# A change to a kernel

A Trainium2 kernel in raw Bass. Each change is traced through the code before it is run; then its result is given, and at the end why.

## The inputs

The reference program's inputs, by name, type and shape:

~~~text
L0_attn_x: float32 [4, 2048, 512]
L0_attn_norm_w: float32 [512]
L0_attn_W_in: float32 [512, 2048]
L0_attn_conv_w: float32 [1024, 1, 4]
L0_attn_conv_b: float32 [1024]
L0_attn_W_x: float32 [1024, 33]
L0_attn_w_dt: float32 [1024]
L0_attn_b_dt: float32 [1024]
L0_attn_A_log: float32 [1024, 16]
L0_attn_D_param: float32 [1024]
L0_attn_W_out: float32 [1024, 512]
L0_ffn_weight: float32 [512, 512]
L0_ffn_bias: float32 [512]
~~~

## The kernel

This version passes the check below. Parts that the changes do not touch are left out, as marked.

~~~python
from contextlib import ExitStack
import concourse.bass as bass
from concourse import mybir
B_SZ, T_LEN, DM, DI, NS, DCONV = 4, 2048, 512, 1024, 16, 4
P = 128
BT = 512
BLOCKS = B_SZ * T_LEN // BT
TILES = BT // P
KM = DM // P
CH = DI // P
NP = 1 + 2 * NS
PAIRS = NS // 2
SLOTS = CH * PAIRS
UNITS = 2 * SLOTS
RING = 4
PRODS = 8
SKIPS = 4
QB = 32
NQ = DM // QB
FP6_MAX = 7.5
LN_EPS, RMS_EPS, Q_EPS = 1e-5, 1e-6, 1e-30
GRID_MAGIC = 1.5 * 2.0 ** 20
EXPONENT = 0x7F800000
AHEAD = -10
X_LOAD, X_STATS, X_RSTD, X_QUANT, X_TRANS, X_EVAC, X_FFN, X_RES, X_RSTD2, X_NORM2, X_SUM, X_STORE, X_TRANS2, X_EVAC2 = (
    AHEAD + i for i in (0, 2, 3, 4, 8, 9, 10, 12, 13, 14, 15, 16, 16, 17))
PRE_STEP = 7
IN_SLOT = [28, 30, 32, 36, 40, 44, 46, 48, 34, 38, 42, 50, 52, 54, 56, 58]
IN_TURN = [sorted(IN_SLOT).index(m) for m in IN_SLOT]
SILU_SLOT = [37, 37, 41, 41, 49, 49, 53, 53]
Z_SILU_SLOT = [5, 5, 15, 15, 23, 23, 31, 31]
PROJ_SLOT = [45, 46, 47, 48, 51, 52, 54, 55]
W_SLOT = (0, 28)
PARAM_SLOT, DT_SLOT = 56, 58
Y_LOAD, Y_OUT, Y_RES, Y_RSTD, Y_QUANT, Y_TRANS, Y_EVAC, Y_FFN, Y_LAST, Y_STORE = (
    5, 3, 7, 8, 12, 16, 17, 17, 19, 20)
POST_STEP = 8
OUT_PARTS = 2
DT_ADD_SLOT, U_SLOT = 60, 61
PAIR_SLOT = [8, 20] + [m for m in range(28, 61) if m % PAIRS in (0, 2, 3, 4)]
GATE = 3
SHARED = 4
(STATS, MOMENTS, NORMED, ABSMAX, SCALE, RSCALE, SCALED, EXPS, MAGIC, ROUND1, ROUND2) = range(1, 12)
PRE_DVE = ROUND2
RESIDUAL2, STATS2, MOMENTS2, NORMED2, RMSED = range(1, 6)
MID_DVE = RMSED
POST_DVE = 1 + ROUND2
VAR_EPS, RSTD, BIASED, DEQUANT = range(1, 5)
FFN_POOL = DEQUANT
VAR_EPS2, RSTD2, VAR_RMS, RSTD_RMS, SUMMED = range(1, 6)
MID_POOL = SUMMED
CONV_STEPS = 5
SP_STEPS = 4
def pre_fills():
    f = []
    for j in range(TILES):
        f += [(PRE_STEP * j + X_TRANS, "trans", j), (PRE_STEP * j + X_FFN, "ffn", j),
              (PRE_STEP * j + X_TRANS2, "trans2", j)]
    for c in range(CH):
        f += [(IN_SLOT[c], "x", c), (IN_SLOT[CH + c], "z", c)]
    return sorted(f)
class Ffn:
    def __init__(self, sb, sem, name):
        f32 = mybir.dt.float32
        self.x = [sb(f"{name}_x{i}", [P, DM], f32) for i in range(2)]
        self.l = sb(f"{name}_l", [P, DM], f32)
        self.q = sb(f"{name}_q", [P, DM], f32)
        self.qT = sb(f"{name}_qT", [P, KM, P], f32)
        self.stats = sb(f"{name}_stats", [P, 6], f32)
        self.mv = sb(f"{name}_mv", [P, 2], f32)
        self.ve = sb(f"{name}_ve", [P, 1], f32)
        self.rstd = sb(f"{name}_rstd", [P, 1], f32)
        self.amax = sb(f"{name}_amax", [P, NQ], f32)
# ... lines 74 to 79 left out
        self.ffn = sem(f"{name}_ffn_out")
        self.bank = None
class SecondNorm:
    def __init__(self, sb, sem, x, xn):
        f32 = mybir.dt.float32
        self.x, self.xn = x, xn
        self.stats = sb("mid_stats", [P, 6], f32)
        self.mv = sb("mid_mv", [P, 2], f32)
        self.ve = sb("mid_ve", [P, 1], f32)
        self.rstd = sb("mid_rstd", [P, 1], f32)
        self.rrms = sb("mid_rrms", [P, 1], f32)
        self.dve = sem("mid_dve")
        self.pool = sem("mid_pool")
def build(nc, x_d, norm_w_d, w_in_d, conv_w_d, conv_b_d, w_x_d, w_dt_d, b_dt_d, a_log_d, d_d, w_out_d,
          ffn_w_d, ffn_b_d, out_d):
    f32, u32 = mybir.dt.float32, mybir.dt.uint32
    ALU, ACT, AX = mybir.AluOpType, mybir.ActivationFunctionType, mybir.AxisListType
    ctx = ExitStack()
    with ctx:
        def sb(name, shape, dt=f32):
            return ctx.enter_context(nc.sbuf_tensor(name, shape, dt))
        def sem(name):
            return ctx.enter_context(nc.semaphore(name))
        params_d = nc.dram_tensor("params_d", [NP, BT], f32, kind="Internal").ap()
        skip_d = nc.dram_tensor("skip_d", [SKIPS, TILES, P, DM], f32, kind="Internal").ap()
# ... lines 105 to 116 left out
        minus_half = sb("minus_half", [P, 1])
        b_all = sb("b_all", [P, NS, BT])
        c_all = sb("c_all", [P, NS, BT])
        xc_shared = sb("xc_shared", [P, SHARED, BT])
        xc_own = [sb(f"xc_own{i}", [P, CH - SHARED, BT]) for i in range(2)]
        zs = [sb(f"zs{i}", [P, CH, BT]) for i in range(2)]
        dt_raw = sb("dt_raw", [P, BT])
        dt = sb("dt", [P, 2, BT])
        dt_pos = sb("dt_pos", [P, BT])
        u = sb("u", [P, 2, BT])
        bx = sb("bx", [P, 2, 2, BT])
        prod = sb("prod", [P, PRODS, BT])
        state = sb("state", [P, CH * NS])
        states = sb("states", [P, B_SZ, CH * NS])
        w_in = [sb(f"w_in{i}", [P, KM, P]) for i in range(2)]
        xnT = sb("xnT", [P, KM, BT])
        conv_in = sb("conv_in", [P, BT + DCONV - 1])
        tail = sb("tail", [P, CH, DCONV - 1])
        tails = sb("tails", [P, B_SZ, CH * (DCONV - 1)])
        pre, post = Ffn(sb, sem, "pre"), Ffn(sb, sem, "post")
        mid = SecondNorm(sb, sem, x=w_in[1][:, :, :].rearrange("p k c -> p (k c)"), xn=conv_in[:, DCONV - 1:])
        params = pre.qT[:, :, :].rearrange("p k c -> p (k c)")[0:NP, :]
        hs = ctx.enter_context(nc.psum_tensor("hs", [P, RING, BT], f32))
        ys = ctx.enter_context(nc.psum_tensor("ys", [P, 2, BT], f32))
        pre.bank = ctx.enter_context(nc.psum_tensor("pre_bank", [P, BT], f32))
        post.bank = ctx.enter_context(nc.psum_tensor("post_bank", [P, BT], f32))
# ... lines 143 to 145 left out
        w_in_loaded = [sem(f"w_in_loaded{i}") for i in range(2)]
        params_stored = sem("params_stored")
        dt_raw_loaded = sem("dt_raw_loaded")
        b_loaded = [sem(f"b_loaded{q}") for q in range(PAIRS)]
        c_loaded = [sem(f"c_loaded{q}") for q in range(PAIRS)]
        skip_stored = sem("skip_stored")
        skip_loaded = [sem(f"skip_loaded{i}") for i in range(2)]
        out_stored = [sem(f"out_stored{i}") for i in range(2)]
        ident_made = sem("ident_made")
        pool_consts = sem("pool_consts")
        set_dve = sem("set_dve")
        set_act = sem("set_act")
        set_pe = sem("set_pe")
        waits_passed = {e.engine: sem(f"waits_passed_{n}")
                        for n, e in (("sp", nc.sync), ("pool", nc.gpsimd), ("dve", nc.vector))}
        trans2 = sem("normed_transposed")
        xnT_ready = sem("xnT_ready")
        in_proj = sem("in_proj")
        proj = sem("ssm_proj")
        conv_in_ready = sem("conv_in_ready")
        conv_dve = sem("conv_dve")
        tail_swap = sem("tail_swap")
        xc_ready = sem("xc_ready")
        z_evacuated = sem("z_evacuated")
        zs_ready = sem("zs_ready")
        params_ready = sem("params_ready")
        softplus = sem("softplus")
        dt_ready = sem("dt_ready")
        u_ready = sem("u_ready")
        decay_ready = sem("decay_ready")
        bx_ready = sem("bx_ready")
        scanned = sem("scanned")
        state_kept = sem("state_kept")
        state_swap = sem("state_swap")
        prod_ready = sem("prod_ready")
        pair_added = sem("pair_added")
        summed = sem("summed")
        gate_dve = sem("gate_dve")
        out_proj = sem("out_proj")
        post_last = sem("post_last")
        fills = pre_fills()
        def wait(eng, s, value):
            if isinstance(value, int) and value <= 0:
                return
            eng.wait_ge(s, value)
        def wait_by_itself(eng, s, value):
            if isinstance(value, int) and value <= 0:
                return
            eng.wait_ge(s, value)
            eng.sem_inc(waits_passed[eng.engine], 1)
        def tile_starting(m, first, step):
            j, r = divmod(m - first, step)
            return j if r == 0 and 0 <= j < TILES else None
        def xc(par, c):
            return xc_shared[:, c, :] if c < SHARED else xc_own[par][:, c - SHARED, :]
        def xc_free(g, c):
            return (g - (1 if c < SHARED else 2) * CH + 1) * 2
        def per_block(x):
            return x[:, :].rearrange("p (n q) -> p n q", q=QB)
        def spread(s):
            return s[:, :].rearrange("p (n o) -> p n o", o=1).to_broadcast((P, NQ, QB))
        def walk(eng, slot):
            def whole(b, par, scan=True, pre_on=True, ahead_on=True, post_on=True, first=0):
                for m in range(first, SLOTS):
                    slot(b, par, m, scan, pre_on, ahead_on, post_on)
            whole(-2, 0, scan=False, pre_on=False, post_on=False, first=SLOTS + AHEAD)
            whole(-1, 1, scan=False, post_on=False)
            whole(0, 0, post_on=False)
            whole(1, 1)
            with eng.Fori(0, (BLOCKS - 4) // 2) as pair:
                for half in range(2):
                    whole(pair * 2 + (2 + half), half)
            whole(BLOCKS - 2, 0, ahead_on=False)
            whole(BLOCKS - 1, 1, pre_on=False, ahead_on=False)
            whole(BLOCKS, 0, scan=False, pre_on=False, ahead_on=False)
        def pre_parts(b, par, m, pre_on, ahead_on):
            if pre_on:
                yield b + 1, 1 - par, m
            if ahead_on and m - SLOTS >= AHEAD:
                yield b + 2, par, m - SLOTS
        block = ctx.enter_context(nc.Block())
        @block.sync
        def _(sp):
# ... lines 229 to 241 left out
            def pre_part(nb, par, m):
                j = tile_starting(m, X_LOAD, PRE_STEP)
                if j is not None:
                    wait_by_itself(sp, mid.dve, (nb * TILES + j - 2) * MID_DVE + RESIDUAL2)
                    sp.dma_start(pre.x[j % 2][:, :], x_d[nb, j * P:(j + 1) * P, :]).then_inc(x_loaded[j % 2], 16)
                j = tile_starting(m, X_STORE, PRE_STEP)
                if j is not None:
                    t = nb * TILES + j
                    wait_by_itself(sp, mid.pool, t * MID_POOL + SUMMED)
                    wait_by_itself(sp, skip_loaded[j % 2], (nb - 2) * (TILES // 2) * 16)
                    sp.dma_start(skip_d[nb % SKIPS, j], pre.l[:, :]).then_inc(skip_stored, 16)
                for f in range(2 * CH):
                    if m == (W_SLOT[f] if f < 2 else sorted(IN_SLOT)[f - 2] + 2):
                        if f == 1:
                            wait_by_itself(sp, mid.pool, (nb + 1) * TILES * MID_POOL)
                            wait_by_itself(sp, mid.dve, (nb + 1) * TILES * MID_DVE)
                        wait_by_itself(sp, in_proj, nb * 2 * CH + f - 1)
                        sp.dma_start(w_in[f % 2][:, :, :], w_in_d[IN_TURN.index(f)]).then_inc(w_in_loaded[f % 2], 16)
                if m == PARAM_SLOT:
                    wait_by_itself(sp, params_ready, nb + 1)
                    for q in range(PAIRS):
                        wait_by_itself(sp, c_loaded[q], nb * 16)
                        wait_by_itself(sp, b_loaded[q], nb * 16)
                    sp.dma_start(params_d, params).then_inc(params_stored, 16)
                    wait_by_itself(sp, params_stored, (nb + 1) * 16)
                    wait_by_itself(sp, softplus, (nb * CH - 1) * SP_STEPS + 2)
                    sp.dma_start(dt_raw[:, :], params_d[0:1, :].to_broadcast((P, BT))).then_inc(dt_raw_loaded, 16)
                for q in range(PAIRS):
                    if m == PARAM_SLOT + max(q, 1):
                        wait_by_itself(sp, bx_ready, nb * SLOTS - PAIRS + q + 1)
                        sp.dma_start(b_all[:, 2 * q:2 * q + 2, :], pair_of_rows(1, q)).then_inc(b_loaded[q], 16)
                    if m == PARAM_SLOT + 2 + q:
                        c_load(nb, q)
            def pair_of_rows(first, q):
                return params_d[first + 2 * q:first + 2 * q + 2, :].rearrange("(o a) t -> o a t", o=1)\
                    .to_broadcast((P, 2, BT))
            def c_load(b, q):
                wait_by_itself(sp, prod_ready, b * UNITS - NS + 2 * q + 2)
                sp.dma_start(c_all[:, 2 * q:2 * q + 2, :], pair_of_rows(1 + NS, q)).then_inc(c_loaded[q], 16)
            def post_part(pb, par, m):
                j = tile_starting(m, Y_LOAD, POST_STEP)
                if j is not None:
                    t = pb * TILES + j
                    wait_by_itself(sp, skip_stored, (t + 1) * 16)
                    wait_by_itself(sp, out_stored[j % 2], (pb * (TILES // 2) + j // 2) * 16)
                    sp.dma_start(post.x[j % 2][:, :], skip_d[pb % SKIPS, j]).then_inc(skip_loaded[j % 2], 16)
                j = tile_starting(m, Y_STORE, POST_STEP)
                if j is not None:
                    wait_by_itself(sp, post_last, pb * TILES + j + 1)
                    sp.dma_start(out_d[pb, j * P:(j + 1) * P, :], post.x[j % 2][:, :]).then_inc(out_stored[j % 2], 16)
            def slot(b, par, m, scan, pre_on, ahead_on, post_on):
                if scan and m + SLOTS - PARAM_SLOT - 2 < PAIRS:
                    c_load(b, m + SLOTS - PARAM_SLOT - 2)
                for part in pre_parts(b, par, m, pre_on, ahead_on):
                    pre_part(*part)
                if post_on:
                    post_part(b - 1, 1 - par, m)
# ... lines 299 to 302 left out
        def _(pool):
            pool.memset(ident[:, :], 0.0).then_inc(ident_made, 1)
            pool.wait_ge(ident_made, 1)
            pool.affine_select(out=ident[:, :], in_=ident[:, :], compare_op=ALU.not_equal, fill=1.0,
                               base=0, pattern=[[-1, P]], channel_multiplier=1).then_inc(ident_made, 1)
            pool.memset(minus_half[:, :], -0.5).then_inc(pool_consts, 1)
            pool.wait_ge(consts_loaded, 10 * 16)
            pool.tensor_scalar(half_bias[:, :], half_bias[:, :], 0.5, None, ALU.mult).then_inc(pool_consts, 1)
            pool.wait_ge(pool_consts, 2)
            def inverse_root(f, steps, t, first, scale, eps, out, moments):
                wait_by_itself(pool, f.dve, moments)
                wait_by_itself(pool, f.pool, t * steps + first - 1)
                pool.tensor_scalar(f.ve[:, :], f.mv[:, 1:2], scale, eps, ALU.mult, ALU.add).then_inc(f.pool, 1)
                pool.wait_ge(f.pool, t * steps + first)
                pool.tensor_tensor(out[:, :], f.ve[:, :], minus_half[:, :], ALU.pow).then_inc(f.pool, 1)
            def add_bias(f, normed, x):
                pool.wait_ge(f.dve, normed)
                pool.tensor_add(x[:, :], x[:, :], half_bias[:, :]).then_inc(f.pool, 1)
            def dequantise(f, rounded):
                pool.wait_ge(f.dve, rounded)
                pool.tensor_tensor(per_block(f.q), per_block(f.q), spread(f.s), ALU.mult).then_inc(f.pool, 1)
            def add_dt(g, p):
                pool.wait_ge(softplus, (g + 1) * SP_STEPS)
                pool.tensor_tensor(dt[:, p, :], dt[:, p, :], dt_pos[:, :], ALU.add).then_inc(dt_ready, 1)
            def make_u(g, p, x):
                wait(pool, dt_ready, g + 1)
                wait(pool, xc_ready, g + 1)
                wait(pool, bx_ready, (g - 1) * PAIRS)
                pool.tensor_tensor(u[:, p, :], dt[:, p, :], x, ALU.mult).then_inc(u_ready, 1)
            def next_pair(b, m):
                k, q = divmod((m + 1) % SLOTS, PAIRS)
                n2 = b * SLOTS + m + 1
                if q == 0:
                    pool.wait_ge(u_ready, b * CH + (m + 1) // PAIRS + 1)
                if k == 0:
                    pool.wait_ge(b_loaded[q], (b + 1 + (m + 1) // SLOTS) * 16)
                wait(pool, scanned, 2 * n2 - 2)
                pool.tensor_tensor(bx[:, (m + 1) % 2, :, :],
                                   u[:, k % 2, :].rearrange("p (o t) -> p o t", o=1).to_broadcast((P, 2, BT)),
                                   b_all[:, 2 * q:2 * q + 2, :], ALU.mult).then_inc(bx_ready, 1)
            def pre_part(nb, par, m):
                j = tile_starting(m, X_RSTD, PRE_STEP)
                if j is not None:
                    t = nb * TILES + j
                    inverse_root(pre, FFN_POOL, t, VAR_EPS, 1.0, LN_EPS, pre.rstd, t * PRE_DVE + MOMENTS)
                j = tile_starting(m, X_QUANT + 1, PRE_STEP)
                if j is not None:
                    add_bias(pre, (nb * TILES + j) * PRE_DVE + NORMED, pre.x[j % 2])
                j = tile_starting(m, X_QUANT + 3, PRE_STEP)
                if j is not None:
                    dequantise(pre, (nb * TILES + j) * PRE_DVE + ROUND2)
                j = tile_starting(m, X_RSTD2, PRE_STEP)
                if j is not None:
                    t = nb * TILES + j
                    moments = t * MID_DVE + MOMENTS2
                    inverse_root(mid, MID_POOL, t, VAR_EPS2, 1.0, LN_EPS, mid.rstd, moments)
                    inverse_root(mid, MID_POOL, t, VAR_RMS, 1.0 + RMS_EPS, RMS_EPS * LN_EPS, mid.rrms, moments)
                j = tile_starting(m, X_SUM, PRE_STEP)
                if j is not None:
                    t = nb * TILES + j
                    pool.wait_ge(mid.dve, t * MID_DVE + NORMED2)
                    pool.tensor_add(pre.l[:, :], pre.l[:, :], mid.x[:, :]).then_inc(mid.pool, 1)
                if m == DT_ADD_SLOT:
                    add_dt(nb * CH, 0)
                if m == U_SLOT:
                    make_u(nb * CH, 0, xc(par, 0))
            def post_part(pb, m):
                j = tile_starting(m, Y_RSTD, POST_STEP)
                if j is not None:
                    t = pb * TILES + j
                    inverse_root(post, FFN_POOL, t, VAR_EPS, 1.0, LN_EPS, post.rstd, t * POST_DVE + 1 + MOMENTS)
                j = tile_starting(m, Y_QUANT + 1, POST_STEP)
                if j is not None:
                    add_bias(post, (pb * TILES + j) * POST_DVE + 1 + NORMED, post.x[j % 2])
                j = tile_starting(m, Y_QUANT + 3, POST_STEP)
                if j is not None:
                    dequantise(post, (pb * TILES + j) * POST_DVE + 1 + ROUND2)
            def slot(b, par, m, scan, pre_on, ahead_on, post_on):
                if scan and m < SLOTS - 1 or pre_on and m == SLOTS - 1:
                    next_pair(b, m)
                if scan and m in PAIR_SLOT:
                    unit = 2 * m - 3
                    pool.wait_ge(prod_ready, b * UNITS + unit + 2)
                    pool.tensor_add(prod[:, unit % PRODS, :], prod[:, unit % PRODS, :],
                                    prod[:, (unit + 1) % PRODS, :]).then_inc(pair_added, 1)
                k, q = divmod(m, PAIRS)
                if scan and q == 5 and k < CH - 1:
                    add_dt(b * CH + k + 1, (k + 1) % 2)
                if scan and q == 6 and k < CH - 1:
                    make_u(b * CH + k + 1, (k + 1) % 2, xc(par, k + 1))
                for part in pre_parts(b, par, m, pre_on, ahead_on):
                    pre_part(*part)
                if post_on:
                    post_part(b - 1, m)
            walk(pool, slot)
        @block.scalar
        def _(act):
            act.wait_ge(consts_loaded, 10 * 16)
            act.preload_act_table_set(EXP_LN)
            act.activation(neg_a[:, :, :], neg_a[:, :, :], ACT.Exp).then_inc(set_act, 1)
            act.wait_ge(set_act, 1)
            act.activation(neg_a[:, :, :], neg_a[:, :, :], ACT.Copy, scale=-1.0).then_inc(set_act, 1)
            act.wait_ge(set_act, 2)
            for r in range(KM):
                act.wait_ge(set_pe, r + 1)
                act.activation(ffn_wT[:, r, :], hs[:, r, :], ACT.Copy).then_inc(set_act, 1)
            def evacuate(f, t):
                act.wait_ge(f.trans, t + 1)
                wait(act, f.ffn, t)
                act.activation(f.qT[:, :, :].rearrange("p k c -> p (k c)"), f.bank[:, :], ACT.Copy)\
                    .then_inc(f.qT_ready, 1)
            def softplus_step(b, c, step):
                g, p = b * CH + c, c % 2
                if step == 1:
                    if c == 0:
                        act.wait_ge(dt_raw_loaded, (b + 1) * 16)
                    wait(act, u_ready, g - 1)
                    wait(act, decay_ready, (g - 1) * NS)
                    act.activation(dt[:, p, :], dt_raw[:, :], ACT.Abs, scale=w_dt[:, c:c + 1],
                                   bias=b_dt[:, c:c + 1]).then_inc(softplus, 1)
                elif step == 2:
                    wait(act, dt_ready, g)
                    act.activation(dt_pos[:, :], dt_raw[:, :], ACT.Relu, scale=w_dt[:, c:c + 1],
                                   bias=b_dt[:, c:c + 1]).then_inc(softplus, 1)
                elif step == 3:
                    act.wait_ge(softplus, g * SP_STEPS + 1)
                    act.activation(dt[:, p, :], dt[:, p, :], ACT.Exp, scale=-1.0).then_inc(softplus, 1)
                else:
                    act.wait_ge(softplus, g * SP_STEPS + 3)
                    act.activation(dt[:, p, :], dt[:, p, :], ACT.Ln, bias=1.0).then_inc(softplus, 1)
            def next_decays(b, m):
                k, q = divmod((m + 1) % SLOTS, PAIRS)
                if q == 0:
                    act.wait_ge(dt_ready, b * CH + (m + 1) // PAIRS + 1)
                for h in range(2):
                    n = b * UNITS + 2 * m + 2 + h
                    wait(act, prod_ready, n - RING + 1)
                    if h == 0:
                        wait(act, state_kept, b * SLOTS + m)
                    act.activation(hs[:, (2 * m + 2 + h) % RING, :], dt[:, k % 2, :], ACT.Exp,
                                   scale=neg_a[:, k, 2 * q + h:2 * q + h + 1]).then_inc(decay_ready, 1)
            def pre_part(nb, par, m):
                j = tile_starting(m, X_EVAC, PRE_STEP)
                if j is not None:
                    wait(act, params_stored, nb * 16)
                    evacuate(pre, nb * TILES + j)
                j = tile_starting(m, X_EVAC2, PRE_STEP)
                if j is not None:
                    act.wait_ge(trans2, nb * TILES + j + 1)
                    wait(act, in_proj, nb * 2 * CH)
                    for kk in range(KM):
                        ins = act.activation(xnT[:, kk, j * P:(j + 1) * P], pre.bank[:, kk * P:(kk + 1) * P],
                                             ACT.Copy, scale=norm_w[:, kk:kk + 1])
                    ins.then_inc(xnT_ready, 1)
                for c in range(CH):
                    g = nb * CH + c
                    if m == IN_SLOT[c] + 2:
                        act.wait_ge(in_proj, nb * 2 * CH + IN_TURN[c] + 1)
                        wait(act, conv_dve, g * CONV_STEPS)
                        act.activation(conv_in[:, DCONV - 1:], pre.bank[:, :], ACT.Copy)
                        wait(act, gate_dve, xc_free(g, c))
                        act.activation(xc(par, c), pre.bank[:, :], ACT.Identity,
                                       scale=conv_w[:, c, DCONV - 1:DCONV], bias=conv_b[:, c:c + 1])\
                            .then_inc(conv_in_ready, 1)
                for c in range(CH):
                    g = nb * CH + c
                    if m == IN_SLOT[CH + c] + 2:
                        act.wait_ge(in_proj, nb * 2 * CH + IN_TURN[CH + c] + 1)
                        wait(act, out_proj, (nb - 1) * TILES)
                        act.activation(zs[par][:, c, :], pre.bank[:, :], ACT.Copy).then_inc(z_evacuated, 1)
                if m in SILU_SLOT:
                    for c in range(CH):
                        if m == SILU_SLOT[c]:
                            act.wait_ge(conv_dve, (nb * CH + c + 1) * CONV_STEPS)
                            act.activation(xc(par, c), xc(par, c), ACT.Silu).then_inc(xc_ready, 1)
                    act.preload_act_table_set(EXP_LN)
                if m == PARAM_SLOT:
                    act.wait_ge(proj, nb + 1)
                    act.wait_ge(pre.ffn, (nb + 1) * TILES)
                    act.activation(params, post.bank[0:NP, :], ACT.Copy).then_inc(params_ready, 1)
                if m in (DT_SLOT, DT_SLOT + 1):
                    for step in ((1, 2), (3, 4))[m - DT_SLOT]:
                        softplus_step(nb, 0, step)
            def slot(b, par, m, scan, pre_on, ahead_on, post_on):
                if scan and m < SLOTS - 1 or pre_on and m == SLOTS - 1:
                    next_decays(b, m)
                k, q = divmod(m, PAIRS)
                if scan and k < CH - 1:
                    for step in {2: (1, 2), 3: (3,), 4: (4,)}.get(q, ()):
                        softplus_step(b, k + 1, step)
                if scan and m in Z_SILU_SLOT:
                    for c in range(CH):
                        if m == Z_SILU_SLOT[c]:
                            act.wait_ge(z_evacuated, b * CH + c + 1)
                            act.activation(zs[par][:, c, :], zs[par][:, c, :], ACT.Silu).then_inc(zs_ready, 1)
                    act.preload_act_table_set(EXP_LN)
                for part in pre_parts(b, par, m, pre_on, ahead_on):
                    pre_part(*part)
                if post_on:
                    j = tile_starting(m, Y_EVAC, POST_STEP)
                    if j is not None:
                        evacuate(post, (b - 1) * TILES + j)
            walk(act, slot)
        @block.tensor
        def _(pe):
            pe.wait_ge(ident_made, 2)
            pe.wait_ge(consts_loaded, 10 * 16)
            pe.wait_ge(set_dve, SET_READY)
            for kk in range(KM):
                for r in range(KM):
                    ins = pe.transpose(hs[:, kk, r * P:(r + 1) * P], b_all[:, r, kk * P:(kk + 1) * P], ident[:, :])
                ins.then_inc(set_pe, 1)
            pe.wait_ge(set_act, 2 + KM)
            def transposes(bank, src, done):
                for kk in range(KM):
                    ins = pe.transpose(bank[:, kk * P:(kk + 1) * P], src[:, kk * P:(kk + 1) * P], ident[:, :])
                ins.then_inc(done, 1)
            def products(bank, lhsT, rhs, total, part, parts, done):
                for kk in range(part * total // parts, (part + 1) * total // parts):
                    ins = pe.matmul(bank, lhsT(kk), rhs(kk), start=kk == 0, stop=kk == total - 1)
                if part == parts - 1:
                    ins.then_inc(done, 1)
            def ffn(f, t):
                pe.wait_ge(f.qT_ready, t + 1)
                products(f.bank[:, :], lambda kk: f.qT[:, kk, :], lambda kk: ffn_wT[:, kk, :], KM, 0, 1, f.ffn)
            def bank_read(nb, fill):
                i = fills.index(fill)
                _, kind, c = fills[i - 1]
                if i == 0:
                    nb = nb - 1
                t, g = nb * TILES + c, nb * CH + c
                s, value = {"trans": (pre.qT_ready, t + 1), "ffn": (mid.dve, t * MID_DVE + RESIDUAL2),
                            "trans2": (xnT_ready, t + 1), "x": (conv_in_ready, g + 1),
                            "z": (z_evacuated, g + 1)}[kind]
                wait(pe, s, value)
            def add_pair(b, m):
                unit = 2 * m - 3
                pe.wait_ge(pair_added, b * len(PAIR_SLOT) + PAIR_SLOT.index(m) + 1)
                pe.matmul(ys[:, unit // NS % 2, :], ident[:, :], prod[:, unit % PRODS, :], start=False, stop=False)\
                    .then_inc(summed, 2)
            def add_unit(b, unit):
                k, i = divmod(unit % UNITS, NS)
                if i == 0:
                    wait(pe, gate_dve, (b * CH + k - 1) * 2 - 1)
                pe.wait_ge(prod_ready, b * UNITS + unit + 1)
                pe.matmul(ys[:, k % 2, :], ident[:, :], prod[:, unit % PRODS, :], start=i == 0, stop=i == NS - 1)\
                    .then_inc(summed, 1)
            def pre_part(nb, par, m):
                for fill in fills:
                    first, kind, c = fill
                    if m != first:
                        continue
                    t, g = nb * TILES + c, nb * CH + c
                    bank_read(nb, fill)
                    if kind == "trans":
                        pe.wait_ge(pre.pool, t * FFN_POOL + DEQUANT)
                        transposes(pre.bank, pre.q, pre.trans)
                    elif kind == "ffn":
                        ffn(pre, t)
                    elif kind == "trans2":
                        pe.wait_ge(mid.dve, t * MID_DVE + RMSED)
                        transposes(pre.bank, mid.xn, trans2)
                    else:
                        f = IN_TURN["xz".index(kind) * CH + c]
                        pe.wait_ge(w_in_loaded[f % 2], (nb * CH + f // 2 + 1) * 16)
                        pe.wait_ge(xnT_ready, (nb + 1) * TILES)
                        products(pre.bank[:, :], lambda kk: w_in[f % 2][:, kk, :], lambda kk: xnT[:, kk, :], KM,
                                 0, 1, in_proj)
                for c in range(CH):
                    if m == PROJ_SLOT[c]:
                        if c == 0:
                            wait(pe, post_last, (nb - 1) * TILES)
                        pe.wait_ge(xc_ready, nb * CH + c + 1)
                        products(post.bank[0:NP, :], lambda kk: w_x[:, kk, :], lambda kk: xc(par, kk), CH, c, CH, proj)
            def post_part(pb, par, m):
                for j in range(TILES):
# ... lines 579 to 598 left out
                    if m == Y_FFN + POST_STEP * j:
                        ffn(post, t)
            def slot(b, par, m, scan, pre_on, ahead_on, post_on):
                if scan and m - 1 in PAIR_SLOT:
                    add_pair(b, m - 1)
                for unit in () if m in PAIR_SLOT else (2 * m - 3, 2 * m - 2):
                    if (scan if unit >= 0 else post_on):
                        add_unit(b, unit)
                for part in pre_parts(b, par, m, pre_on, ahead_on):
                    pre_part(*part)
                if post_on:
                    post_part(b - 1, 1 - par, m)
            walk(pe, slot)
        @block.vector
        def _(dve):
# ... lines 614 to 621 left out
            def bc(v):
                return v.rearrange("p (n o) -> p n o", o=1).to_broadcast((P, KM * NQ, QB))
            done = [1]
            def chain(ins):
                ins.then_inc(set_dve, 1)
                done[0] += 1
                dve.wait_ge(set_dve, done[0])
# ... lines 629 to 647 left out
            dve.wait_ge(pool_consts, 2)
            def normalise(f, base, x, part):
                def wait_step(s):
                    dve.wait_ge(f.dve, base + s)
                if part == 0:
                    dve.tensor_scalar(f.l[:, :], x[:, :], f.mv[:, 0:1], f.rstd[:, 0:1], ALU.subtract, ALU.mult)\
# ... lines 654 to 677 left out
                if part == 2:
# ... lines 679 to 683 left out
                    yield
            def moments(f, x, base, step):
                dve.bn_stats(f.stats[:, :], x[:, :]).then_inc(f.dve, 1)
                yield
                wait_by_itself(dve, f.dve, base + step)
                dve.bn_aggr(f.mv[:, :], f.stats[:, :]).then_inc(f.dve, 1)
                yield
            def ffn_residual(f, t, x, out, done):
                dve.wait_ge(f.ffn, t + 1)
                dve.wait_ge(f.pool, t * FFN_POOL + BIASED)
                dve.scalar_tensor_tensor(out=out[:, :], in0=f.bank[:, :], scalar=0.5, in1=x[:, :], op0=ALU.mult,
                                         op1=ALU.add).then_inc(done, 1)
                yield
            def pre_steps(nb, par, m):
                j = tile_starting(m, X_STATS, PRE_STEP)
                if j is not None:
                    base = (nb * TILES + j) * PRE_DVE
                    tile_of_buffer = nb * (TILES // 2) + j // 2
                    dve.wait_ge(x_loaded[j % 2], (tile_of_buffer + 1) * 16)
                    wait(dve, pre.dve, base)
                    yield from moments(pre, pre.x[j % 2], base, STATS)
                for part in range(3):
                    j = tile_starting(m, X_QUANT + part, PRE_STEP)
                    if j is not None:
                        t = nb * TILES + j
                        if part == 0:
                            dve.wait_ge(pre.pool, t * FFN_POOL + RSTD)
                            wait(dve, skip_stored, (t - 1) * 16)
                        if part == 1:
                            wait(dve, pre.trans, t)
                        yield from normalise(pre, t * PRE_DVE, pre.x[j % 2], part)
                j = tile_starting(m, X_RES, PRE_STEP)
                if j is not None:
                    t = nb * TILES + j
                    base = t * MID_DVE
                    wait(dve, mid.pool, t * MID_POOL)
                    wait(dve, in_proj, nb * 2 * CH)
                    yield from ffn_residual(pre, t, pre.x[j % 2], mid.x, mid.dve)
                    dve.wait_ge(mid.dve, base + RESIDUAL2)
                    yield from moments(mid, mid.x, base, STATS2)
                j = tile_starting(m, X_NORM2, PRE_STEP)
                if j is not None:
                    t = nb * TILES + j
                    dve.wait_ge(mid.pool, t * MID_POOL + RSTD_RMS)
                    wait(dve, skip_stored, t * 16)
                    wait(dve, pre.dve, (t + (j < TILES - 1)) * PRE_DVE + PRE_DVE)
                    dve.tensor_scalar(pre.l[:, :], mid.x[:, :], mid.mv[:, 0:1], mid.rstd[:, 0:1], ALU.subtract,
                                      ALU.mult).then_inc(mid.dve, 1)
                    yield
                    wait(dve, trans2, t)
                    wait(dve, conv_dve, nb * CH * CONV_STEPS)
                    dve.tensor_scalar(mid.xn[:, :], mid.x[:, :], mid.mv[:, 0:1], mid.rrms[:, 0:1], ALU.subtract,
                                      ALU.mult).then_inc(mid.dve, 1)
                    yield
                if m == IN_SLOT[0] and not (isinstance(nb, int) and nb == 0):
                    flat = tail[:, :, :].rearrange("p c k -> p (c k)")
                    wait_by_itself(dve, conv_dve, nb * CH * CONV_STEPS)
                    dve.tensor_copy(tails[:, (nb - 1) % B_SZ, :], flat).then_inc(tail_swap, 1)
                    yield
                    wait_by_itself(dve, tail_swap, nb * 2 - 1)
                    dve.tensor_copy(flat, tails[:, nb % B_SZ, :]).then_inc(tail_swap, 1)
                    yield
                for c in range(CH):
                    if m != IN_SLOT[c] + 3:
                        continue
                    base = (nb * CH + c) * CONV_STEPS
                    y = xc(par, c)
                    def tap(i):
                        return dve.scalar_tensor_tensor(out=y, in0=conv_in[:, i:i + BT], scalar=conv_w[:, c, i:i + 1],
                                                        in1=y, op0=ALU.mult, op1=ALU.add)
                    dve.wait_ge(conv_in_ready, nb * CH + c + 1)
                    wait(dve, tail_swap, nb * 2)
                    dve.tensor_copy(conv_in[:, 0:DCONV - 1], tail[:, c, :]).then_inc(conv_dve, 1)
                    yield
                    dve.wait_ge(conv_dve, base + 1)
                    tap(2).then_inc(conv_dve, 1)
                    yield
                    dve.tensor_copy(tail[:, c, :], conv_in[:, BT:]).then_inc(conv_dve, 1)
                    yield
                    dve.wait_ge(conv_dve, base + 2)
                    tap(1).then_inc(conv_dve, 1)
                    yield
                    dve.wait_ge(conv_dve, base + 4)
                    tap(0).then_inc(conv_dve, 1)
                    yield
            def post_steps(pb, m):
                j = tile_starting(m, Y_RES, POST_STEP)
                if j is not None:
                    t = pb * TILES + j
                    base = t * POST_DVE
                    dve.wait_ge(out_proj, t + 1)
                    dve.wait_ge(skip_loaded[j % 2], (pb * (TILES // 2) + j // 2 + 1) * 16)
                    x = post.x[j % 2]
                    dve.tensor_tensor(x[:, :], post.bank[:, :], x[:, :], ALU.add).then_inc(post.dve, 1)
                    yield
                    dve.wait_ge(post.dve, base + 1)
                    yield from moments(post, x, base + 1, STATS)
                for part in range(3):
                    j = tile_starting(m, Y_QUANT + part, POST_STEP)
                    if j is not None:
                        t = pb * TILES + j
                        if part == 0:
                            dve.wait_ge(post.pool, t * FFN_POOL + RSTD)
                        if part == 1:
                            wait(dve, post.trans, t)
                        yield from normalise(post, t * POST_DVE + 1, post.x[j % 2], part)
                j = tile_starting(m, Y_LAST, POST_STEP)
                if j is not None:
                    t = pb * TILES + j
                    yield from ffn_residual(post, t, post.x[j % 2], post.x[j % 2], post_last)
            def gate(g, k, par):
                y, x, z = ys[:, k % 2, :], xc(par, k), zs[par][:, k, :]
                dve.wait_ge(summed, (g + 1) * NS)
                dve.wait_ge(xc_ready, g + 1)
                dve.scalar_tensor_tensor(out=x, in0=x, scalar=d_par[:, k:k + 1], in1=y, op0=ALU.mult,
                                         op1=ALU.add).then_inc(gate_dve, 1)
                yield
                dve.wait_ge(gate_dve, 2 * g + 1)
                dve.wait_ge(zs_ready, g + 1)
                dve.tensor_tensor(z, x, z, ALU.mult).then_inc(gate_dve, 1)
                yield
            def scan_steps(b, par, m):
                k, q = divmod(m, PAIRS)
                if q == GATE and k:
                    yield from gate(b * CH + k - 1, k - 1, par)
            def product(b, unit):
                i = unit % NS
                n = b * UNITS + unit
                dve.wait_ge(scanned, n + 1)
                wait(dve, summed, n - PRODS + 1)
                if 0 <= unit < NS:
                    dve.wait_ge(c_loaded[i // 2], (b + 1) * 16)
                dve.tensor_tensor(prod[:, unit % PRODS, :], hs[:, unit % RING, :], c_all[:, i, :], ALU.mult)\
                    .then_inc(prod_ready, 1)
            def slot(b, par, m, scan, pre_on, ahead_on, post_on):
                side = [scan_steps(b, par, m)] if scan else []
                side += [pre_steps(*part) for part in pre_parts(b, par, m, pre_on, ahead_on)]
                if post_on:
                    side.append(post_steps(b - 1, m))
                    if m == GATE:
                        side.append(gate(b * CH - 1, CH - 1, 1 - par))
                def one_more():
                    while side:
                        s = side.pop(0)
                        if next(s, side) is not side:
                            side.append(s)
                            return
                if scan:
                    k, q = divmod(m, PAIRS)
                    if m == 0 and post_on:
                        wait_by_itself(dve, state_kept, b * SLOTS)
                        dve.tensor_copy(states[:, (b - 1) % B_SZ, :], state[:, :]).then_inc(state_swap, 1)
                        wait_by_itself(dve, state_swap, b * 2 - 1)
                        dve.tensor_copy(state[:, :], states[:, b % B_SZ, :]).then_inc(state_swap, 1)
                        dve.wait_ge(state_swap, b * 2)
                    for h in range(2):
                        unit = 2 * m + h
                        i = 2 * q + h
                        dve.wait_ge(decay_ready, b * UNITS + unit + 1)
                        if h == 0:
                            dve.wait_ge(bx_ready, b * SLOTS + m + 1)
                        dve.tensor_tensor_scan(hs[:, unit % RING, :], hs[:, unit % RING, :], bx[:, m % 2, h, :],
                                               state[:, k * NS + i:k * NS + i + 1], ALU.mult, ALU.add)\
                            .then_inc(scanned, 1)
                        one_more()
                        if unit or post_on:
                            product(b, unit - 1)
                        one_more()
                    dve.wait_ge(scanned, b * UNITS + 2 * m + 2)
                    dve.tensor_copy(state[:, k * NS + 2 * q:k * NS + 2 * q + 2],
                                    hs[:, 2 * m % RING:2 * m % RING + 2, BT - 1]).then_inc(state_kept, 1)
                elif post_on and m == 0:
                    product(b, -1)
                while side:
                    one_more()
            walk(dve, slot)
EXP_LN = "natural_log_exp_and_others"
SET_READY = 15
_INS = ["L0_attn_x", "L0_attn_norm_w", "L0_attn_W_in", "L0_attn_conv_w", "L0_attn_conv_b", "L0_attn_W_x",
        "L0_attn_w_dt", "L0_attn_b_dt", "L0_attn_A_log", "L0_attn_D_param", "L0_attn_W_out",
        "L0_ffn_weight", "L0_ffn_bias"]
def kernel(**inputs):
    import numpy as np
    import concourse.bacc as bacc
    from concourse.bass_utils import run_bass_kernel_spmd
    nc = bacc.Bacc("TRN2", target_bir_lowering=False, num_devices=1, dynamic_dma_scratch_size=1024)
    per_seq = T_LEN // BT
    arrays, args = {}, []
    for name in _INS:
        a = np.ascontiguousarray(inputs[name])
        if name == "L0_attn_x":
            a = np.ascontiguousarray(a.reshape(B_SZ, per_seq, BT, DM).transpose(1, 0, 2, 3)).reshape(BLOCKS, BT, DM)
        if name == "L0_attn_W_in":
            a = np.ascontiguousarray(a.reshape(KM, P, 2 * CH, P).transpose(2, 1, 0, 3))
        arrays[f"in_{name}"] = a
        args.append(nc.dram_tensor(f"in_{name}", a.shape, mybir.dt.from_np(a.dtype), kind="ExternalInput").ap())
    out = nc.dram_tensor("out_dram", (BLOCKS, BT, DM), mybir.dt.float32, kind="ExternalOutput").ap()
    build(nc, *args, out)
    r = run_bass_kernel_spmd(nc, [arrays], core_ids=[0])
    y = r.results[0]["out_dram"]
    return np.ascontiguousarray(y.reshape(per_seq, B_SZ, BT, DM).transpose(1, 0, 2, 3)).reshape(B_SZ, T_LEN, DM)
~~~

## The check

Each version is built for the chip and then run in the instruction-level simulator with its race detector on. The run must end, and the outputs must be finite and agree with the reference within bounds. A version can fail by a data race, a semaphore race, a deadlock, NaN or inf, wrong values, a read of memory that it has not written, or a refusal by the build. The simulator fills memory that was never written with NaN and refuses most reads of bytes that still belong to an earlier tile.

## Change 1, to the kernel above

~~~diff
--- before.py
+++ after.py
@@ -14,6 +14,7 @@
 UNITS = 2 * SLOTS
 RING = 4
 PRODS = 8
+SWAP_SLOTS = 8
 SKIPS = 4
 QB = 32
 NQ = DM // QB
@@ -49,7 +50,7 @@
 FFN_POOL = DEQUANT
 VAR_EPS2, RSTD2, VAR_RMS, RSTD_RMS, SUMMED = range(1, 6)
 MID_POOL = SUMMED
-CONV_STEPS = 5
+CONV_STEPS = 3
 SP_STEPS = 4
 def pre_fills():
     f = []
@@ -164,6 +165,7 @@
         proj = sem("ssm_proj")
         conv_in_ready = sem("conv_in_ready")
         conv_dve = sem("conv_dve")
+        tail_act = sem("tail_act")
         tail_swap = sem("tail_swap")
         xc_ready = sem("xc_ready")
         z_evacuated = sem("z_evacuated")
@@ -430,16 +432,20 @@
                 else:
                     act.wait_ge(softplus, g * SP_STEPS + 3)
                     act.activation(dt[:, p, :], dt[:, p, :], ACT.Ln, bias=1.0).then_inc(softplus, 1)
-            def next_decays(b, m):
+            def next_decays(b, m, keep):
                 k, q = divmod((m + 1) % SLOTS, PAIRS)
                 if q == 0:
                     act.wait_ge(dt_ready, b * CH + (m + 1) // PAIRS + 1)
                 for h in range(2):
                     n = b * UNITS + 2 * m + 2 + h
+                    bank = (2 * m + 2 + h) % RING
                     wait(act, prod_ready, n - RING + 1)
-                    if h == 0:
-                        wait(act, state_kept, b * SLOTS + m)
-                    act.activation(hs[:, (2 * m + 2 + h) % RING, :], dt[:, k % 2, :], ACT.Exp,
+                    if keep:
+                        col = (2 * m + 2 + h - RING) % UNITS
+                        act.activation(state[:, col:col + 1], hs[:, bank, BT - 1:BT], ACT.Copy)\
+                            .then_inc(state_kept, 1)
+                        act.wait_ge(state_kept, n - RING + 1)
+                    act.activation(hs[:, bank, :], dt[:, k % 2, :], ACT.Exp,
                                    scale=neg_a[:, k, 2 * q + h:2 * q + h + 1]).then_inc(decay_ready, 1)
             def pre_part(nb, par, m):
                 j = tile_starting(m, X_EVAC, PRE_STEP)
@@ -459,7 +465,12 @@
                     if m == IN_SLOT[c] + 2:
                         act.wait_ge(in_proj, nb * 2 * CH + IN_TURN[c] + 1)
                         wait(act, conv_dve, g * CONV_STEPS)
+                        if c == 0:
+                            wait(act, tail_swap, nb * 2)
+                        act.activation(conv_in[:, 0:DCONV - 1], tail[:, c, :], ACT.Copy).then_inc(tail_act, 1)
                         act.activation(conv_in[:, DCONV - 1:], pre.bank[:, :], ACT.Copy)
+                        act.wait_ge(tail_act, 2 * g + 1)
+                        act.activation(tail[:, c, :], pre.bank[:, BT - DCONV + 1:], ACT.Copy).then_inc(tail_act, 1)
                         wait(act, gate_dve, xc_free(g, c))
                         act.activation(xc(par, c), pre.bank[:, :], ACT.Identity,
                                        scale=conv_w[:, c, DCONV - 1:DCONV], bias=conv_b[:, c:c + 1])\
@@ -485,7 +496,7 @@
                         softplus_step(nb, 0, step)
             def slot(b, par, m, scan, pre_on, ahead_on, post_on):
                 if scan and m < SLOTS - 1 or pre_on and m == SLOTS - 1:
-                    next_decays(b, m)
+                    next_decays(b, m, scan and (m > 0 or post_on))
                 k, q = divmod(m, PAIRS)
                 if scan and k < CH - 1:
                     for step in {2: (1, 2), 3: (3,), 4: (4,)}.get(q, ()):
@@ -737,7 +748,7 @@
                     yield
                 if m == IN_SLOT[0] and not (isinstance(nb, int) and nb == 0):
                     flat = tail[:, :, :].rearrange("p c k -> p (c k)")
-                    wait_by_itself(dve, conv_dve, nb * CH * CONV_STEPS)
+                    wait_by_itself(dve, tail_act, nb * CH * 2)
                     dve.tensor_copy(tails[:, (nb - 1) % B_SZ, :], flat).then_inc(tail_swap, 1)
                     yield
                     wait_by_itself(dve, tail_swap, nb * 2 - 1)
@@ -752,18 +763,12 @@
                         return dve.scalar_tensor_tensor(out=y, in0=conv_in[:, i:i + BT], scalar=conv_w[:, c, i:i + 1],
                                                         in1=y, op0=ALU.mult, op1=ALU.add)
                     dve.wait_ge(conv_in_ready, nb * CH + c + 1)
-                    wait(dve, tail_swap, nb * 2)
-                    dve.tensor_copy(conv_in[:, 0:DCONV - 1], tail[:, c, :]).then_inc(conv_dve, 1)
+                    tap(2).then_inc(conv_dve, 1)
                     yield
                     dve.wait_ge(conv_dve, base + 1)
-                    tap(2).then_inc(conv_dve, 1)
-                    yield
-                    dve.tensor_copy(tail[:, c, :], conv_in[:, BT:]).then_inc(conv_dve, 1)
+                    tap(1).then_inc(conv_dve, 1)
                     yield
                     dve.wait_ge(conv_dve, base + 2)
-                    tap(1).then_inc(conv_dve, 1)
-                    yield
-                    dve.wait_ge(conv_dve, base + 4)
                     tap(0).then_inc(conv_dve, 1)
                     yield
             def post_steps(pb, m):
@@ -830,12 +835,15 @@
                             return
                 if scan:
                     k, q = divmod(m, PAIRS)
-                    if m == 0 and post_on:
-                        wait_by_itself(dve, state_kept, b * SLOTS)
-                        dve.tensor_copy(states[:, (b - 1) % B_SZ, :], state[:, :]).then_inc(state_swap, 1)
-                        wait_by_itself(dve, state_swap, b * 2 - 1)
-                        dve.tensor_copy(state[:, :], states[:, b % B_SZ, :]).then_inc(state_swap, 1)
-                        dve.wait_ge(state_swap, b * 2)
+                    if m in (0, SWAP_SLOTS) and post_on:
+                        half = m // SWAP_SLOTS
+                        cols = slice(half * UNITS // 2, (half + 1) * UNITS // 2)
+                        swaps = (b - 1) * 4 + half * 2
+                        wait_by_itself(dve, state_kept, b * UNITS - (1 - half) * UNITS // 2)
+                        dve.tensor_copy(states[:, (b - 1) % B_SZ, cols], state[:, cols]).then_inc(state_swap, 1)
+                        wait_by_itself(dve, state_swap, swaps + 1)
+                        dve.tensor_copy(state[:, cols], states[:, b % B_SZ, cols]).then_inc(state_swap, 1)
+                        dve.wait_ge(state_swap, swaps + 2)
                     for h in range(2):
                         unit = 2 * m + h
                         i = 2 * q + h
@@ -849,9 +857,6 @@
                         if unit or post_on:
                             product(b, unit - 1)
                         one_more()
-                    dve.wait_ge(scanned, b * UNITS + 2 * m + 2)
-                    dve.tensor_copy(state[:, k * NS + 2 * q:k * NS + 2 * q + 2],
-                                    hs[:, 2 * m % RING:2 * m % RING + 2, BT - 1]).then_inc(state_kept, 1)
                 elif post_on and m == 0:
                     product(b, -1)
                 while side:
~~~

### Trace

1. The hunks, in order.
- `SWAP_SLOTS = 8` is a new constant.
- `CONV_STEPS` goes from 5 to 3, which rescales every `conv_dve` wait.
- A new semaphore `tail_act` is added.
- `next_decays` gains `keep`: ScalarE copies `hs[:, bank, BT-1]` into `state[:, col]`, increments `state_kept` once per unit, and waits on it. The old `state_kept` wait goes.
- ScalarE `pre_part` gains two copies, `tail` to `conv_in[:, 0:3]` and `pre.bank[:, 509:]` to `tail`, with waits on `tail_swap` and `tail_act`.
- `keep = scan and (m > 0 or post_on)`.
- The VectorE tail swap waits on `tail_act` at `nb*16`.
- VectorE loses both tail copies and its `tail_swap` wait; three taps remain.
- The state swap runs in two halves, at `m = 0` and `m = 8`.
- The VectorE state copy and its `scanned` wait go.

2. Constants. CH = 8, NS = 16, PAIRS = 8, so SLOTS = 64 and UNITS = 128. `state` has 128 columns, and the scan of unit `2m+h` reads column `k*16 + 2q + h = 2m+h`.

3. Do the `state_kept` counts match? At slot m, `n = 128b + 2m+2+h`, and the unit copied is n-4, in bank n % 4.
- b=-1, m=63: `scan` is false, no copy; decays for n = 0, 1.
- b=0, m=0: `post_on` is false, no copy; n = 2, 3.
- b=0, m=1: n=4, col 0, count 1, wait 1. n=5, col 1, count 2.
- b=0, m=63: n = 128, 129, cols 124, 125, count 126.
- b=1, m=0: n = 130, 131, cols 126, 127, count 128.
The count after unit u is u+1, which equals `n - RING + 1`. In the last block `pre_on` is false, m=63 is skipped, and nothing waits for the missing counts.

4. Is the ScalarE read of `hs` ordered? `wait(act, prod_ready, n - RING + 1)` passes after `product` of unit n-4, which itself waited `scanned` at n-3. So the scan has written the bank and the product has finished reading it. The Exp overwrite follows `act.wait_ge(state_kept, n - RING + 1)`. The next scan into the bank waits `decay_ready`. The copy is fp32 from PSUM to SBUF on ScalarE, which the Trainium skill, "PSUM — Partial Sum Buffer", allows. No two engines meet in one bank.

5. Is the ScalarE write of `state[:, col]` ordered against VectorE? The scan of unit u reads column u, and the write follows `prod_ready` u+1, hence that scan. The swap of that column precedes the scan in the same block, behind `dve.wait_ge(state_swap, swaps + 2)`. Both earlier VectorE accesses are behind the write.

6. The first half swap, m=0. `half = 0`, `cols = 0:64`, wait `state_kept >= 128b - 64`. For b=1 that is 64: units 0 to 63 are kept, by ScalarE slot 32 of block 0. `swaps = 0`, waits 1 and 2. The scans of slots 0 to 7 read columns 0 to 15, already swapped. ScalarE writes to columns 124 to 127 at this time are disjoint. This half holds.

7. The second half, m=8. `half = 1`, `cols = 64:128`, wait `state_kept >= 128b`, so 128 for b=1; waits 3 and 4. Count 128 needs ScalarE slot 0 of block 1, which needs `prod_ready` 128, the `product(b, -1)` of VectorE slot 0. That precedes slot 8, so no cycle forms. Columns 64 and up are first scanned at m=32. ScalarE is then writing low columns only: col 64 needs `prod_ready` for unit 64, which follows the swap. For b=2 `swaps = 4`, and for b=15 it is 56; four increments per block agree. `whole(BLOCKS, ...)` has `scan=False` and swaps nothing. Block b restores `states[:, b % 4]`, saved at block b-3 from block b-4, as before.

8. The removed `scanned` wait. `product` still waits `scanned` n+1 before reading. The removed ScalarE wait guarded `hs` against the VectorE state copy, which no longer exists. The ScalarE state copy waits on nothing of VectorE beyond `prod_ready`, which ScalarE already waited on.

9. The initial contents of `state`, `states`, `tail` and `tails` are set in lines left out; the first reads for block 0 keep their place, except that `tail` is now first read by ScalarE. ScalarE reaches slot 30 after `in_proj`, which descends from `xnT_ready`, `trans2` and `mid.dve`, after VectorE's `chain` waits on `set_dve`. TensorE also waited `set_dve` at `SET_READY`.

10. `conv_dve` counts. Three taps per g; waits `base+1` and `base+2` chain the writes to `y`. The users `g*3`, `(g+1)*3` for Silu and `nb*8*3` for `mid.xn` all mean that the last tap is complete, and each tap waited for its predecessor.

11. The ScalarE conv slot, g = 8nb + c. The order is A: `conv_in[:, 0:3]` from `tail`, increment; B: `conv_in[:, 3:]` from the bank, no increment; wait `tail_act >= 2g+1`; C: `tail` from the bank, increment; D: `xc`, `conv_in_ready`. For g=0 the wait is 1, for g=1 it is 3, two increments per g. A's overwrite follows `conv_dve >= 3g`. C's overwrite of `tail[:, c]` follows A's read through the wait. `pre.bank[:, 509:]` holds the same three columns as `conv_in[:, 512:515]`.

12. Does `conv_in_ready` cover A, B and C? A is covered by the explicit wait. B relied on D's increment before the change, with a `gate_dve` wait between them. C reads `pre.bank`, which TensorE refills after `conv_in_ready` g+1. C has its own increment, which TensorE does not wait on. The PSUM page gives ScalarE a strict FIFO queue and says engine-attached updates fire on completion; the Trainium skill does not say outright that completion follows FIFO order. B's bank read stands in the identical position, ahead of D and released by D's increment, so C needs no ordering that B lacks. Later fills add nothing weaker.

13. A's read of `tail[:, c]` against earlier writes. For nb ≥ 1 the swap rewrites all of `tail`. It waits `tail_act >= 16nb`, so all copies of block nb-1 are done, and c=0 waits `tail_swap >= 2nb`. Later c follow that wait in the queue. The swap sits at VectorE slot 28 and the wait at ScalarE slot 30, while the `tail_act` count comes from slot 50 of the previous block, so no cycle arises. A writes columns 0:3, outside `mid.xn`.

14. Space: no new buffer, one more semaphore.

15. Weighing. The counts of `state_kept`, `state_swap`, `tail_act` and `conv_dve` agree on first, middle and last trips, and no cycle was found. The riskiest new access is the ScalarE write of `state[:, col]` beside the half swaps, closed by `wait_by_itself(dve, state_kept, b * UNITS - (1 - half) * UNITS // 2)` and the `prod_ready` wait. A residual risk is C's bank read, released only by D's increment. The version is expected to pass.

Verdict before the run: it passes the check (chance of passing: 77 in 100).

### Result

The version passed the check.

## Why change 1 passed

A near version failed with a data race:

~~~text
PsumBankConflict: PSUM bank conflict (core 0): Activation READ(hs) and the earlier DVE READ(hs) both use PSUM bank 0, partitions 0-31, and nothing orders them: the earlier instruction is DVE instruction #122 and engine Activation is only synchronized with DVE instructions through #121.
Prior Instruction I-14870 : DVE TensorTensor wait:S[c_loaded0]>=16 out=[dt.float32@prod_set:[[4096, 128], [1, 512]]] in=[dt.float32@hs_set:[[2048, 128], [1, 512]], dt.float32@c_all_set:[[8192, 128], [1, 512]]] op=AluOpType.mult  update:S[prod_ready]++1
[cut]
~~~

From that version to this one:

~~~diff
--- before.py
+++ after.py
@@ -15,4 +15,5 @@
 RING = 4
 PRODS = 8
+SWAP_SLOTS = 8
 SKIPS = 4
 QB = 32
@@ -432,10 +433,5 @@
                     act.wait_ge(softplus, g * SP_STEPS + 3)
                     act.activation(dt[:, p, :], dt[:, p, :], ACT.Ln, bias=1.0).then_inc(softplus, 1)
-            def keep_states(b, m):
-                first = (2 * m - 2) % UNITS
-                act.wait_ge(scanned, b * UNITS + 2 * m)
-                act.activation(state[:, first:first + 2], hs[:, first % RING:first % RING + 2, BT - 1], ACT.Copy)\
-                    .then_inc(state_kept, 1)
-            def next_decays(b, m):
+            def next_decays(b, m, keep):
                 k, q = divmod((m + 1) % SLOTS, PAIRS)
                 if q == 0:
@@ -443,8 +439,12 @@
                 for h in range(2):
                     n = b * UNITS + 2 * m + 2 + h
+                    bank = (2 * m + 2 + h) % RING
                     wait(act, prod_ready, n - RING + 1)
-                    if h == 0:
-                        wait(act, state_kept, b * SLOTS + m)
-                    act.activation(hs[:, (2 * m + 2 + h) % RING, :], dt[:, k % 2, :], ACT.Exp,
+                    if keep:
+                        col = (2 * m + 2 + h - RING) % UNITS
+                        act.activation(state[:, col:col + 1], hs[:, bank, BT - 1:BT], ACT.Copy)\
+                            .then_inc(state_kept, 1)
+                        act.wait_ge(state_kept, n - RING + 1)
+                    act.activation(hs[:, bank, :], dt[:, k % 2, :], ACT.Exp,
                                    scale=neg_a[:, k, 2 * q + h:2 * q + h + 1]).then_inc(decay_ready, 1)
             def pre_part(nb, par, m):
@@ -496,8 +496,6 @@
                         softplus_step(nb, 0, step)
             def slot(b, par, m, scan, pre_on, ahead_on, post_on):
-                if scan and (m or post_on):
-                    keep_states(b, m)
                 if scan and m < SLOTS - 1 or pre_on and m == SLOTS - 1:
-                    next_decays(b, m)
+                    next_decays(b, m, scan and (m > 0 or post_on))
                 k, q = divmod(m, PAIRS)
                 if scan and k < CH - 1:
@@ -838,10 +836,13 @@
                 if scan:
                     k, q = divmod(m, PAIRS)
-                    if m == 0 and post_on:
-                        wait_by_itself(dve, state_kept, b * SLOTS)
-                        dve.tensor_copy(states[:, (b - 1) % B_SZ, :], state[:, :]).then_inc(state_swap, 1)
-                        wait_by_itself(dve, state_swap, b * 2 - 1)
-                        dve.tensor_copy(state[:, :], states[:, b % B_SZ, :]).then_inc(state_swap, 1)
-                        dve.wait_ge(state_swap, b * 2)
+                    if m in (0, SWAP_SLOTS) and post_on:
+                        half = m // SWAP_SLOTS
+                        cols = slice(half * UNITS // 2, (half + 1) * UNITS // 2)
+                        swaps = (b - 1) * 4 + half * 2
+                        wait_by_itself(dve, state_kept, b * UNITS - (1 - half) * UNITS // 2)
+                        dve.tensor_copy(states[:, (b - 1) % B_SZ, cols], state[:, cols]).then_inc(state_swap, 1)
+                        wait_by_itself(dve, state_swap, swaps + 1)
+                        dve.tensor_copy(state[:, cols], states[:, b % B_SZ, cols]).then_inc(state_swap, 1)
+                        dve.wait_ge(state_swap, swaps + 2)
                     for h in range(2):
                         unit = 2 * m + h
~~~

The riskiest place is the new ScalarE read of `hs`, a PSUM tensor that VectorE also reads in `product`. The Trainium skill, "PSUM — Partial Sum Buffer", states that two engines on one bank and quadrant at once collide, a read against a read included. In this kernel, where `product` does not wait for the copy, the copy is therefore safe only after the product of the same unit has completed. It stands behind `wait(act, prod_ready, n - RING + 1)`: for n = 4 the wait is 1, the increment of the product of unit 0 in bank 0. The bank's next user, the Exp, follows `act.wait_ge(state_kept, n - RING + 1)`.

The near version copied in `keep_states` behind `act.wait_ge(scanned, b * UNITS + 2 * m)` alone. At b = 0, m = 1 that is 2, the scan of unit 1, while `product` of unit 0 is issued after that scan. The message names the pair: an Activation read of `hs` and I-14870, the multiply that increments `prod_ready`, both in bank 0.

The later copy rules out the whole swap as it stood in slot 0. Count 128 now needs `product(b, -1)`, which VectorE issues after the swap of slot 0, so a whole swap there would wait on its own later instruction (not run). The upper columns swap at `SWAP_SLOTS` instead.

The trace in hindsight. Step 4 decided it, naming the `prod_ready` wait before the copy. Step 6 is right in "kept, by ScalarE slot 32 of block 0": slot m copies units 2m-2 and 2m-1, so slot 32 copies 62 and 63; that holds. 

Step 9 rested on left-out lines for the first contents of `state`, `states`, `tail` and `tails`. Step 12 closed the bank read of the `tail` copy by likeness to the passing code. The pass settles that the simulator accepts `conv_in_ready` as cover for that read and finds no unwritten read; on the chip it is not run.

To carry over. When a read of a PSUM tile moves to another engine, check that it is ordered against every other engine's access to that bank and quadrant, readers included, and not only behind the writer. Then recount the waits on the moved increment for a cycle with the engine that releases it.
